# A change to a kernel

A Trainium2 kernel in raw Bass for eight cores. Each change is traced through the code before it is run; then its result is given, and at the end why.

## The inputs

From the reference program:

~~~python
kernel_name = 'mk_rec_standalone_d1_rec_r8_981db7'
_drawn_inputs = setup_inputs
def setup_inputs(seed: int=0):
    np.random.seed(seed)
    _w = jnp.asarray
    def _rec_inputs():
        import jax
        import jax.numpy as jnp
        _rk = jax.random.key(seed)
        r_query = -9.80646e-05 + 1.00041 * jax.random.normal(jax.random.fold_in(_rk, 1), (2048, 128), jnp.float32)
        r_keys = -9.97791e-05 + 0.999858 * jax.random.normal(jax.random.fold_in(_rk, 2), (2048, 200, 128), jnp.float32)
        r_mask = jax.random.randint(jax.random.fold_in(_rk, 3), (2048, 200), 0, 2, jnp.int32)
        return (r_query, r_keys, r_mask)
    r_query, r_keys, r_mask = _rec_inputs()
    def _L0_rec_setup():
        import jax, jax.numpy as jnp
        import numpy as np
        EMBED_DIM = 128
        HIDDEN_DIM = 64
        BATCH = 512
        SEQ_LEN = 200
        NEG_INF = -1000000000.0
        key = jax.random.key(seed)
        ks = jax.random.split(key, 9)
        d, h = (EMBED_DIM, HIDDEN_DIM)
        query = jax.random.normal(ks[0], (BATCH, d), dtype=jnp.float32)
        keys = jax.random.normal(ks[1], (BATCH, SEQ_LEN, d), dtype=jnp.float32)
        mask = jax.random.randint(ks[2], (BATCH, SEQ_LEN), 0, 2, dtype=jnp.int32)
        s1 = 1.0 / np.sqrt(4 * d)
        s2 = 1.0 / np.sqrt(h)
        W1 = jax.random.uniform(ks[3], (4 * d, h), jnp.float32, -s1, s1)
        b1 = jax.random.uniform(ks[4], (h,), jnp.float32, -s1, s1)
        W2 = jax.random.uniform(ks[5], (h, h), jnp.float32, -s2, s2)
        b2 = jax.random.uniform(ks[6], (h,), jnp.float32, -s2, s2)
        W3 = jax.random.uniform(ks[7], (h, 1), jnp.float32, -s2, s2)
        b3 = jax.random.uniform(ks[8], (1,), jnp.float32, -s2, s2)
        return {'query': query, 'keys': keys, 'mask': mask, 'W1': W1, 'b1': b1, 'W2': W2, 'b2': b2, 'W3': W3, 'b3': b3}
    _L0_rec_all = _L0_rec_setup()
    _L0_rec_in = {k: v for k, v in _L0_rec_all.items() if k in ('W1', 'b1', 'W2', 'b2', 'W3', 'b3')}
    del _L0_rec_all
    return {'r_query': r_query, 'r_keys': r_keys, 'r_mask': r_mask, 'L0_rec_W1': _L0_rec_in['W1'], 'L0_rec_b1': _L0_rec_in['b1'], 'L0_rec_W2': _L0_rec_in['W2'], 'L0_rec_b2': _L0_rec_in['b2'], 'L0_rec_W3': _L0_rec_in['W3'], 'L0_rec_b3': _L0_rec_in['b3']}
def setup_inputs(seed=0):
    import zlib
    import numpy as np
    out = dict(_drawn_inputs(seed))
    spreads = {}
    factors = {'L0_rec_b1': 8.0, 'L0_rec_b2': 2.989}
    for name, (base, spread) in spreads.items():
        noise = np.random.default_rng([zlib.crc32(name.encode()), seed]).standard_normal(out[name].shape)
        drawn = base * np.exp(spread * noise) if base else spread * noise
        out[name] = jnp.asarray(drawn.astype(out[name].dtype))
    for name, factor in factors.items():
        out[name] = (out[name] * factor).astype(out[name].dtype)
    return out
~~~

## The kernel

This version passes the check below.

~~~python
from contextlib import ExitStack
import numpy as np
import concourse.bass as bass
import concourse.mybir as mybir
from concourse.alu_op_type import AluOpType as ALU
F32 = mybir.dt.float32
BF16 = mybir.dt.bfloat16
I32 = mybir.dt.int32
U8 = mybir.dt.uint8
ACT = mybir.ActivationFunctionType
AX = mybir.AxisListType
P = 128
NCORES = 8
NEG_INF = -1000000000.0
B, S, D, H = 2048 // NCORES, 200, 128, 64
CB = 16
NCH = B // CB
STEP = CB // 2
NSTEP = B // STEP
QT = 2 * S
RING = 7
MASK_AFTER = 5
PIECES = [(0, 0, 4), (0, 4, 8), (0, 8, 12), (0, 12, 16), (1, 0, 8), (1, 8, 16), (2, 0, 8), (2, 8, 16)]
PARTS = 3
QUADS, R4 = 4, 4
W1_AT, QT_AT, EARLY = 0, 4 * H, 4 * H + B
W2_AT = EARLY
W3_AT, B1_AT, B2_AT, B3_AT = (W2_AT + H + n for n in range(4))
SEL_AT = B3_AT + 1
NOT0_AT, IS2_AT = SEL_AT + R4, SEL_AT + R4 + 1
PARAMS = IS2_AT + 1
WE_ROWS = 88
WE_EARLY, WE_START = 32, 60
BURST = 2
BANKS = 4
JUNK = 4
WARM = 7
OUT_PARTS = 2
SOFTMAX_OPS = [[[0], [1], []], [[2], [3], [4]], [[5, 6], [], []]]
def l3_step(n):
    return 2 * n + 3
def broadcast_plan():
    units = [(n, u, q) for n in range(NCH) for u in range(2) for q in range(QUADS)]
    plan, place = [], 0
    while sum(map(len, plan)) < len(units):
        done = sum(map(len, plan))
        plan.append([k for k in range(done, min(done + BURST, len(units)))
                     if place >= 2 * l3_step(units[k][0]) + len(SOFTMAX_OPS) + (units[k][0] < NCH - 1)])
        place += 1
    return units, plan
UNITS, PLAN = broadcast_plan()
LAST_STEP = (len(PLAN) + 1) // 2
def units_at(t, place):
    return PLAN[2 * t + place] if 0 <= 2 * t + place < len(PLAN) else []
def row_of(k, j):
    _, u, q = UNITS[k]
    return STEP * (q // 2) + 4 * j + 2 * u + q % 2
HELPED = [110, 112, 114, 116, 118, 121, 123]
def helped_at(t, place):
    return [k for k in units_at(t, place) if k in HELPED]
def summed_through(k):
    return 2 * (k + 1 - sum(x <= k for x in HELPED))
def bank_plan():
    plan, last = {}, {bank: None for bank in range(BANKS)}
    def take(use):
        bank = next(iter(last))
        plan[use] = bank, last.pop(bank)
        last[bank] = use
    for t in range(LAST_STEP):
        if t == NSTEP + 1:
            last = {**{BANKS + j: None for j in range(2)}, **last}
        for n in range(NCH):
            if t == l3_step(n):
                take(("scores", n))
        for k in units_at(t, 0) + units_at(t, 1):
            take(("unit", k))
    return plan
BANK = bank_plan()
def build_program():
    nc = bass.Bass("TRN2", target_bir_lowering=False)
    keys = nc.dram_tensor("keys", (NCH, D, CB * S), F32, kind="ExternalInput").ap()
    params = nc.dram_tensor("params", (P, PARAMS), F32, kind="ExternalInput").ap()
    mask = nc.dram_tensor("mask", (QUADS * R4 * PARTS, NCH, S), I32, kind="ExternalInput").ap()
    out = nc.dram_tensor("out", (D, B), F32, kind="ExternalOutput").ap()
    with ExitStack() as ctx:
        def sb(name, shape, dt=F32):
            return ctx.enter_context(nc.sbuf_tensor(name, shape, dt))
        def ps(name):
            return ctx.enter_context(nc.psum_tensor(name, [P, 512], F32))
        def sem(name):
            return ctx.enter_context(nc.semaphore(name))
        ring = sb("ring", [P, RING, CB * S])
        we = sb("we", [P, B, H])
        par = sb("par", [P, PARAMS])
        mask_sb = sb("mask_sb", [P, NCH, S], I32)
        dropped = sb("dropped", [P, NCH, S], U8)
        w_key = sb("w_key", [P, H])
        w_query = sb("w_query", [P, H])
        w3_sb = sb("w3_sb", [P, 2, 32])
        warm = sb("warm", [P, 512], BF16)
        sel = sb("sel", [P, R4, P], BF16)
        neg = sb("neg", [P, S])
        bias1 = sb("bias1", [P, B // 2])
        h1 = sb("h1", [P, 2, 2, QT])
        h2 = sb("h2", [P, 2, 2, 2, QT])
        sc = sb("sc", [P, 2, S])
        pr = sb("pr", [P, 2, S])
        nmax = sb("nmax", [P, 2])
        rsum = sb("rsum", [P, 2])
        rinv = sb("rinv", [P, 2])
        high = sb("high", [P, S], BF16)
        rest = sb("rest", [P, S])
        middle = sb("middle", [P, S], BF16)
        parts = sb("parts", [P, 2, S], BF16)
        help_prob = [h1[:, x, 0, :] for x in range(2)]
        help_prod = [h1[:, x, 1, :] for x in range(2)]
        junk = sb("junk", [P, JUNK, S])
        out_t = sb("out_t", [P, B])
        w4 = par[:, W1_AT + 3 * H:W1_AT + 4 * H]
        q_t = par[:, QT_AT:QT_AT + B]
        w2 = par[:, W2_AT:W2_AT + H]
        ps_1 = [ps("ps_10"), ps("ps_11")]
        ps_2 = [ps("ps_20"), ps("ps_21")]
        ps_b = [ps(f"ps_b{i}") for i in range(BANKS)] + ps_1
        early_loaded = sem("early_loaded")
        params_loaded = sem("params_loaded")
        mask_loaded = sem("mask_loaded")
        first_keys = [sem(f"first_keys{i}") for i in range(len(PIECES))]
        keys_loaded = [sem(f"keys_loaded{i}") for i in range(RING)]
        w1_ready = sem("w1_ready")
        w1_copied = sem("w1_copied")
        qw_done = sem("qw_done")
        bias1_ready = sem("bias1_ready")
        cleared = sem("cleared")
        warm_ready = sem("warm_ready")
        mask_cleared = sem("mask_cleared")
        w3_ready = sem("w3_ready")
        sel_ready = sem("sel_ready")
        mask_ready = sem("mask_ready")
        we_rows = sem("we_rows")
        we_slice = sem("we_slice")
        l1_done = sem("l1_done")
        relu1_done = sem("relu1_done")
        l2_done = sem("l2_done")
        relu2_done = sem("relu2_done")
        l3_done = sem("l3_done")
        scores_copied = sem("scores_copied")
        masked = sem("masked")
        max_ready = sem("max_ready")
        exp_done = sem("exp_done")
        split = sem("split")
        parts_ready = sem("parts_ready")
        bc_done = sem("bc_done")
        rows_summed = sem("rows_summed")
        help_copied = sem("help_copied")
        help_product = sem("help_product")
        help_summed = sem("help_summed")
        stored = sem("stored")
        block = ctx.enter_context(nc.Block())
        @block.sync
        def _(sp):
            sp.dma_start(par[:, 0:EARLY], params[:, 0:EARLY]).then_inc(early_loaded, 16)
            for i, (n, i0, i1) in enumerate(PIECES):
                sp.dma_start(ring[:, n, i0 * S:i1 * S], keys[n][:, i0 * S:i1 * S]).then_inc(first_keys[i], 16)
                if i == MASK_AFTER:
                    sp.wait_ge(mask_cleared, 1)
                    for q in range(QUADS):
                        sp.dma_start(mask_sb[32 * q:32 * q + R4 * PARTS, :, :],
                                     mask[q * R4 * PARTS:(q + 1) * R4 * PARTS]).then_inc(mask_loaded, 16)
            for n in range(PIECES[-1][0] + 1, NCH):
                if n >= RING:
                    sp.wait_ge(rows_summed, CB * (n - RING + 1))
                sp.dma_start(ring[:, n % RING, :], keys[n]).then_inc(keys_loaded[n % RING], 16)
            for part in range(OUT_PARTS):
                rows = slice(part * B // OUT_PARTS, (part + 1) * B // OUT_PARTS)
                sp.wait_ge(rows_summed, summed_through(rows.stop // 2 - 1))
                if rows.stop == B:
                    sp.wait_ge(help_summed, 2 * len(HELPED))
                sp.dma_start(out[:, rows], out_t[:, rows]).then_inc(stored, 16)
            sp.wait_ge(stored, 16 * OUT_PARTS)
        @block.gpsimd
        def _(pool):
            nc.gpsimd.memset(w3_sb[:, :, :], 0.0).then_inc(cleared, 1)
            nc.gpsimd.memset(neg[:, :], NEG_INF).then_inc(cleared, 1)
            nc.gpsimd.memset(mask_sb[:, :, :], 0).then_inc(mask_cleared, 1)
            pool.wait_ge(params_loaded, 16)
            nc.gpsimd.tensor_copy(sel[:, :, :], par[:, SEL_AT:SEL_AT + R4].unsqueeze(2).to_broadcast([P, R4, P])
                                  ).then_inc(sel_ready, 1)
            pool.wait_ge(w1_ready, 2)
            for h in range(H):
                ins = nc.gpsimd.tensor_scalar(we[:, WE_ROWS:, h], q_t[:, WE_ROWS:], w4[:, h:h + 1], w_key[:, h:h + 1],
                                              ALU.mult, ALU.add)
            ins.then_inc(we_slice, 1)
            for x, k in enumerate(HELPED):
                n = UNITS[k][0]
                pool.wait_ge(help_copied, x + 1)
                for j in range(2):
                    if x >= 2:
                        pool.wait_ge(help_summed, 2 * (x - 2) + j + 1)
                    i = row_of(k, j)
                    nc.gpsimd.tensor_tensor(help_prod[x % 2][:, j * S:(j + 1) * S], help_prob[x % 2][:, j * S:(j + 1) * S],
                                            ring[:, n % RING, i * S:(i + 1) * S], ALU.mult).then_inc(help_product, 1)
        @block.scalar
        def _(act):
            act.dma_start(par[:, EARLY:], params[:, EARLY:]).then_inc(params_loaded, 16)
            act.wait_ge(params_loaded, 16)
            act.wait_ge(qw_done, 1)
            nc.scalar.activation(bias1[:, :], ps_2[0][:, 0:B // 2], ACT.Identity,
                                 bias=par[:, B1_AT:B1_AT + 1]).then_inc(bias1_ready, 1)
            act.wait_ge(bias1_ready, 1)
            def relu1(t, j):
                k = 2 * t + j
                act.wait_ge(l1_done, k + 1)
                if t >= 2:
                    act.wait_ge(l2_done, 2 * (t - 1))
                for u in range(2):
                    ins = nc.scalar.activation(h1[:, t % 2, j, u * S:(u + 1) * S], ps_1[k % 2][:, u * S:(u + 1) * S],
                                               ACT.Relu, bias=bias1[:, 2 * k + u:2 * k + u + 1])
                ins.then_inc(relu1_done, 1)
            def relu2(t, half):
                n = t // 2
                act.wait_ge(l2_done, 2 * t + half + 1)
                if n >= 2:
                    act.wait_ge(l3_done, n - 1)
                nc.scalar.activation(h2[:, n % 2, t % 2, half, :], ps_2[half][:, 0:QT], ACT.Relu,
                                     bias=par[:, B2_AT:B2_AT + 1]).then_inc(relu2_done, 1)
            def copy_scores(n):
                act.wait_ge(l3_done, n + 1)
                if n >= 2:
                    act.wait_ge(exp_done, n - 1)
                nc.scalar.activation(sc[:, n % 2, :], ps_b[BANK["scores", n][0]][:, 0:S], ACT.Identity,
                                     bias=par[:, B3_AT:B3_AT + 1]).then_inc(scores_copied, 1)
            def exps(n):
                act.wait_ge(max_ready, n + 1)
                nc.scalar.activation(pr[:, n % 2, :], sc[:, n % 2, :], ACT.Exp, bias=nmax[:, n % 2:n % 2 + 1],
                                     accum_out=rsum[:, n % 2:n % 2 + 1]).then_inc(exp_done, 1)
            def help_copy(k):
                x = HELPED.index(k)
                act.wait_ge(bc_done, k + 1)
                if x >= 2:
                    act.wait_ge(help_product, 2 * (x - 1))
                nc.scalar.copy(help_prob[x % 2], ps_b[BANK["unit", k][0]][:, 0:QT]).then_inc(help_copied, 1)
            def help_sum(k):
                x = HELPED.index(k)
                for j in range(2):
                    act.wait_ge(help_product, 2 * x + j + 1)
                    r = CB * UNITS[k][0] + row_of(k, j)
                    product = help_prod[x % 2][:, j * S:(j + 1) * S]
                    nc.scalar.activation(product, product, ACT.Copy,
                                         accum_out=out_t[:, r:r + 1]).then_inc(help_summed, 1)
            for t in range(LAST_STEP + 1):
                if t < NSTEP:
                    relu1(t, 0)
                for n in range(NCH):
                    if t == l3_step(n):
                        copy_scores(n)
                if t < NSTEP:
                    relu1(t, 1)
                for k in helped_at(t, 0):
                    help_copy(k)
                for n in range(NCH):
                    if t == l3_step(n):
                        exps(n)
                if 1 <= t <= NSTEP:
                    for half in range(2):
                        relu2(t - 1, half)
                for k in helped_at(t - 1, 1):
                    help_sum(k)
                for k in helped_at(t, 1):
                    help_copy(k)
                for k in helped_at(t, 0):
                    help_sum(k)
        @block.tensor
        def _(pe):
            pe.wait_ge(warm_ready, 1)
            for _ in range(WARM):
                pe.matmul(ps_b[0][:, :], warm[:, 0:P], warm[:, :], start=True, stop=True)
            pe.wait_ge(w1_ready, 2)
            for half in range(2):
                mm = pe.matmul(ps_2[0][half * H:(half + 1) * H, 0:B // 2], w_query[:, :], q_t[:, half:B:2],
                               start=True, stop=True)
            mm.then_inc(qw_done, 1)
            pe.wait_ge(params_loaded, 16)
            def layer1(t, j):
                k, n = 2 * t + j, t // 2
                i0 = 4 * k % CB
                if n <= PIECES[-1][0]:
                    for i, piece in enumerate(PIECES):
                        if piece[:2] == (n, i0):
                            pe.wait_ge(first_keys[i], 16)
                elif i0 == 0:
                    pe.wait_ge(keys_loaded[n % RING], 16 * (n // RING + (n % RING > PIECES[-1][0])))
                if 4 * k < WE_ROWS:
                    pe.wait_ge(we_rows, k + 1)
                elif 4 * k == WE_ROWS:
                    pe.wait_ge(we_slice, 1)
                if k >= 2:
                    pe.wait_ge(relu1_done, k - 1)
                for u in range(2):
                    for half in range(2):
                        r = 4 * k + 2 * u + half
                        i = r % CB
                        mm = pe.matmul(ps_1[k % 2][half * H:(half + 1) * H, u * S:(u + 1) * S], we[:, r, :],
                                       ring[:, n % RING, i * S:(i + 1) * S], start=True, stop=True)
                mm.then_inc(l1_done, 1)
            def layer2(t):
                pe.wait_ge(relu1_done, 2 * t + 2)
                for half in range(2):
                    if t >= 1:
                        pe.wait_ge(relu2_done, 2 * (t - 1) + half + 1)
                    for j in range(2):
                        mm = pe.matmul(ps_2[half][j * H:(j + 1) * H, 0:QT], w2[half * H:(half + 1) * H, :],
                                       h1[half * H:(half + 1) * H, t % 2, j, :], start=True, stop=True)
                    mm.then_inc(l2_done, 1)
            def free_bank(use, number):
                bank, former = BANK[use, number]
                if former and former[0] == "scores":
                    pe.wait_ge(scores_copied, former[1] + 1)
                elif former and former[1] in HELPED:
                    pe.wait_ge(help_copied, HELPED.index(former[1]) + 1)
                elif former:
                    pe.wait_ge(rows_summed, summed_through(former[1]))
                return ps_b[bank]
            def layer3(n):
                pe.wait_ge(relu2_done, 4 * (n + 1))
                if n == 0:
                    pe.wait_ge(w3_ready, 1)
                bank = free_bank("scores", n)
                for u in range(2):
                    for q in range(QUADS):
                        mm = pe.matmul(bank[32 * q:32 * (q + 1), 0:S], w3_sb[:, u, :],
                                       h2[:, n % 2, q // 2, q % 2, u * S:(u + 1) * S], start=u == 0, stop=u == 1)
                mm.then_inc(l3_done, 1)
            def broadcast(units):
                for k in units:
                    if k == 0:
                        pe.wait_ge(sel_ready, 1)
                    pe.wait_ge(parts_ready, UNITS[k][0] + 1)
                    free_bank("unit", k)
                for j in range(2):
                    for k in units:
                        n, u, q = UNITS[k]
                        mm = pe.matmul(ps_b[BANK["unit", k][0]][:, j * S:(j + 1) * S],
                                       sel[32 * q:32 * (q + 1), 2 * u + j, :], parts[32 * q:32 * (q + 1), n % 2, :],
                                       start=True, stop=True)
                        if j == 1:
                            mm.then_inc(bc_done, 1)
            for t in range(LAST_STEP):
                if t < NSTEP:
                    layer1(t, 0)
                for n in range(NCH):
                    if t == l3_step(n):
                        layer3(n)
                if t < NSTEP:
                    layer1(t, 1)
                broadcast(units_at(t, 0))
                if 1 <= t <= NSTEP:
                    layer2(t - 1)
                broadcast(units_at(t, 1))
        @block.vector
        def _(dve):
            nc.vector.memset(warm[:, :], 0.0).then_inc(warm_ready, 1)
            dve.wait_ge(early_loaded, 16)
            w1 = [par[:, W1_AT + n * H:W1_AT + (n + 1) * H] for n in range(4)]
            w_key_ps = ps_b[BANKS - 1][:, 0:H]
            nc.vector.tensor_tensor(w_key_ps, w1[1], w1[2], ALU.subtract).then_inc(w1_copied, 1)
            nc.vector.tensor_tensor(w_query[:, :], w1[0], w1[2], ALU.add).then_inc(w1_ready, 1)
            nc.vector.tensor_tensor(w_key[:, :], w1[1], w1[2], ALU.subtract).then_inc(w1_ready, 1)
            dve.wait_ge(w1_copied, 1)
            def weights(k):
                for r in range(4 * k, 4 * k + 4):
                    ins = nc.vector.scalar_tensor_tensor(out=we[:, r, :], in0=w4, scalar=q_t[:, r:r + 1],
                                                         in1=w_key_ps if 4 * k < WE_EARLY else w_key[:, :],
                                                         op0=ALU.mult, op1=ALU.add)
                ins.then_inc(we_rows, 1)
            for k in range(WE_EARLY // 4):
                weights(k)
            dve.wait_ge(params_loaded, 16)
            dve.wait_ge(cleared, 2)
            for u in range(2):
                for j in range(2):
                    ins = nc.vector.tensor_copy(w3_sb[j * H:(j + 1) * H, u, 2 * u + j:2 * u + j + R4 * (PARTS - 1) + 1:R4],
                                                par[j * H:(j + 1) * H, W3_AT:W3_AT + 1].to_broadcast([H, PARTS]))
            ins.then_inc(w3_ready, 1)
            def convert_mask(n0, n1):
                dve.wait_ge(mask_loaded, 16 * QUADS)
                nc.vector.tensor_scalar(dropped[:, n0:n1, :], mask_sb[:, n0:n1, :], 0, None,
                                        ALU.is_equal).then_inc(mask_ready, 1)
            dve.wait_ge(w1_ready, 2)
            for k in range(WE_EARLY // 4, WE_START // 4):
                weights(k)
            convert_mask(0, 2)
            later = {3: [(weights, 15), (weights, 16)], 4: [(weights, 17), (weights, 18)],
                     5: [(convert_mask, 2, 5), (weights, 19)], 6: [(weights, 20), (weights, 21)],
                     9: [(convert_mask, 5, 9)], 13: [(convert_mask, 9, NCH)]}
            converted = [1, 1, 2, 2, 2, 3, 3, 3, 3] + [4] * (NCH - 9)
            def softmax(n, op):
                b = n % 2
                if op == 0:
                    dve.wait_ge(scores_copied, n + 1)
                    dve.wait_ge(mask_ready, converted[n])
                    nc.vector.copy_predicated(sc[:, b, :], dropped[:, n, :], neg[:, :]).then_inc(masked, 1)
                elif op == 1:
                    dve.wait_ge(masked, n + 1)
                    nc.vector.tensor_reduce(nmax[:, b:b + 1], sc[:, b, :], AX.X, ALU.max, negate=True).then_inc(max_ready, 1)
                elif op == 2:
                    dve.wait_ge(exp_done, n + 1)
                    nc.vector.reciprocal(rinv[:, b:b + 1], rsum[:, b:b + 1]).then_inc(split, 1)
                elif op == 3:
                    dve.wait_ge(split, 4 * n + 1)
                    nc.vector.tensor_scalar(high[:, :], pr[:, b, :], rinv[:, b:b + 1], par[:, NOT0_AT:NOT0_AT + 1],
                                            ALU.mult, ALU.mult).then_inc(split, 1)
                elif op == 4:
                    dve.wait_ge(split, 4 * n + 2)
                    nc.vector.scalar_tensor_tensor(out=rest[:, :], in0=pr[:, b, :], scalar=rinv[:, b:b + 1],
                                                   in1=high[:, :], op0=ALU.mult, op1=ALU.add).then_inc(split, 1)
                elif op == 5:
                    dve.wait_ge(split, 4 * n + 3)
                    nc.vector.tensor_scalar(middle[:, :], rest[:, :], par[:, IS2_AT:IS2_AT + 1], None, ALU.mult).then_inc(split, 1)
                else:
                    dve.wait_ge(split, 4 * n + 4)
                    nc.vector.tensor_tensor(parts[:, b, :], rest[:, :], middle[:, :], ALU.add).then_inc(parts_ready, 1)
            def sum_rows(k):
                n = UNITS[k][0]
                bank = ps_b[BANK["unit", k][0]]
                dve.wait_ge(bc_done, k + 1)
                for j in range(2):
                    m = summed_through(k) - 2 + j
                    i = row_of(k, j)
                    if m >= JUNK:
                        dve.wait_ge(rows_summed, m - JUNK + 1)
                    nc.vector.scalar_tensor_tensor(
                        out=junk[:, m % JUNK, :], in0=ring[:, n % RING, i * S:(i + 1) * S],
                        scalar=1.0, in1=bank[:, j * S:(j + 1) * S], op0=ALU.mult, op1=ALU.mult,
                        accum_out=out_t[:, CB * n + i:CB * n + i + 1]).then_inc(rows_summed, 1)
            def softmax_at(place, x):
                for n in range(NCH):
                    since = place - 2 * l3_step(n)
                    for op in SOFTMAX_OPS[since][x] if 0 <= since < len(SOFTMAX_OPS) else []:
                        softmax(n, op)
            for t in range(LAST_STEP):
                for place in range(2):
                    ks = units_at(t, place)
                    for x in range(BURST + 1):
                        softmax_at(2 * t + place, x)
                        if x < len(ks) and ks[x] not in HELPED:
                            sum_rows(ks[x])
                for work, *args in later.get(t, []):
                    work(*args)
    return nc
def kernel(r_query, r_keys, r_mask, L0_rec_W1, L0_rec_b1, L0_rec_W2, L0_rec_b2, L0_rec_W3, L0_rec_b3):
    from concourse.bass_utils import run_bass_kernel_spmd
    query, keys, mask = (np.asarray(a) for a in (r_query, r_keys, r_mask))
    w1, b1, w2, b2, w3, b3 = (np.asarray(a) for a in (L0_rec_W1, L0_rec_b1, L0_rec_W2, L0_rec_b2, L0_rec_W3, L0_rec_b3))
    place = np.arange(P) % 32
    sel = ((place[:, None] % R4 == np.arange(R4)) & (place[:, None] < R4 * PARTS)).astype(np.float32)
    not0 = np.where(place >= R4, -1.0, 0.0).astype(np.float32)[:, None]
    is2 = np.where(place >= 2 * R4, -1.0, 0.0).astype(np.float32)[:, None]
    w1_cols = w1.reshape(4, D, H).transpose(1, 0, 2).reshape(D, 4 * H)
    twice = [np.concatenate([a, a], axis=0) for a in (w2, w3.reshape(H, 1), b1.reshape(H, 1), b2.reshape(H, 1))]
    b3_col = np.repeat(b3.reshape(1, 1), P, axis=0)
    in_maps = []
    for core in range(NCORES):
        rows = slice(core * B, (core + 1) * B)
        keys_t = np.ascontiguousarray(keys[rows].reshape(NCH, CB, S, D).transpose(0, 3, 1, 2)).reshape(NCH, D, CB * S)
        params = np.concatenate([w1_cols, query[rows].T, *twice, b3_col, sel, not0, is2], axis=1)
        m = mask[rows].reshape(NCH, 2, 2, 2, 2, S).transpose(1, 4, 3, 2, 0, 5).reshape(QUADS, 1, R4, NCH, S)
        m = np.concatenate([m] * PARTS, axis=1).reshape(QUADS * PARTS * R4, NCH, S)
        in_maps.append({"keys": keys_t, "params": np.ascontiguousarray(params),
                        "mask": np.ascontiguousarray(m)})
    nc = build_program()
    res = run_bass_kernel_spmd(nc, in_maps, core_ids=list(range(NCORES)))
    return np.concatenate([res.results[core]["out"].T for core in range(NCORES)], axis=0)
~~~

## The check

Each version is built for the chip and then run in the instruction-level simulator with its race detector on. The run must end, and the outputs must be finite and agree with the reference within bounds. A version can fail by a data race, a semaphore race, a deadlock, NaN or inf, wrong values, a read of memory that it has not written, or a refusal by the build. The simulator fills memory that was never written with NaN and refuses most reads of bytes that still belong to an earlier tile.

## Change 1, to the kernel above

~~~diff
--- before.py
+++ after.py
@@ -23,6 +23,7 @@
 PIECES = [(0, 0, 4), (0, 4, 8), (0, 8, 12), (0, 12, 16), (1, 0, 8), (1, 8, 16), (2, 0, 8), (2, 8, 16)]
 PARTS = 3
 QUADS, R4 = 4, 4
+QUAD_ORDER = (0, 2, 1, 3)
 W1_AT, QT_AT, EARLY = 0, 4 * H, 4 * H + B
 W2_AT = EARLY
 W3_AT, B1_AT, B2_AT, B3_AT = (W2_AT + H + n for n in range(4))
@@ -40,7 +41,7 @@
 def l3_step(n):
     return 2 * n + 3
 def broadcast_plan():
-    units = [(n, u, q) for n in range(NCH) for u in range(2) for q in range(QUADS)]
+    units = [(n, u, q) for n in range(NCH) for u in range(2) for q in QUAD_ORDER]
     plan, place = [], 0
     while sum(map(len, plan)) < len(units):
         done = sum(map(len, plan))
@@ -98,7 +99,7 @@
         w_query = sb("w_query", [P, H])
         w3_sb = sb("w3_sb", [P, 2, 32])
         warm = sb("warm", [P, 512], BF16)
-        sel = sb("sel", [P, R4, P], BF16)
+        sel = sb("sel", [P, 2, R4, H], BF16)
         neg = sb("neg", [P, S])
         bias1 = sb("bias1", [P, B // 2])
         h1 = sb("h1", [P, 2, 2, QT])
@@ -135,6 +136,7 @@
         warm_ready = sem("warm_ready")
         mask_cleared = sem("mask_cleared")
         w3_ready = sem("w3_ready")
+        sel_cleared = sem("sel_cleared")
         sel_ready = sem("sel_ready")
         mask_ready = sem("mask_ready")
         we_rows = sem("we_rows")
@@ -182,10 +184,20 @@
         def _(pool):
             nc.gpsimd.memset(w3_sb[:, :, :], 0.0).then_inc(cleared, 1)
             nc.gpsimd.memset(neg[:, :], NEG_INF).then_inc(cleared, 1)
+            nc.gpsimd.memset(sel[:, :, :, :], 0.0).then_inc(sel_cleared, 1)
             nc.gpsimd.memset(mask_sb[:, :, :], 0).then_inc(mask_cleared, 1)
             pool.wait_ge(params_loaded, 16)
-            nc.gpsimd.tensor_copy(sel[:, :, :], par[:, SEL_AT:SEL_AT + R4].unsqueeze(2).to_broadcast([P, R4, P])
-                                  ).then_inc(sel_ready, 1)
+            pool.wait_ge(sel_cleared, 1)
+            pool.wait_ge(mask_cleared, 1)
+            pool.wait_ge(cleared, 2)
+            for q in range(QUADS):
+                if q:
+                    pool.wait_ge(sel_ready, q)
+                rows = slice(32 * q, 32 * (q + 1))
+                nc.gpsimd.tensor_copy(sel[rows, q % 2, :, :],
+                                      par[rows, SEL_AT:SEL_AT + R4].unsqueeze(2).to_broadcast([32, R4, H])
+                                      ).then_inc(sel_ready, 1)
+            pool.wait_ge(sel_ready, QUADS)
             pool.wait_ge(w1_ready, 2)
             for h in range(H):
                 ins = nc.gpsimd.tensor_scalar(we[:, WE_ROWS:, h], q_t[:, WE_ROWS:], w4[:, h:h + 1], w_key[:, h:h + 1],
@@ -334,15 +346,17 @@
             def broadcast(units):
                 for k in units:
                     if k == 0:
-                        pe.wait_ge(sel_ready, 1)
+                        pe.wait_ge(sel_ready, QUADS)
                     pe.wait_ge(parts_ready, UNITS[k][0] + 1)
                     free_bank("unit", k)
                 for j in range(2):
                     for k in units:
                         n, u, q = UNITS[k]
-                        mm = pe.matmul(ps_b[BANK["unit", k][0]][:, j * S:(j + 1) * S],
-                                       sel[32 * q:32 * (q + 1), 2 * u + j, :], parts[32 * q:32 * (q + 1), n % 2, :],
-                                       start=True, stop=True)
+                        pair = slice(64 * (q // 2), 64 * (q // 2 + 1))
+                        for half in range(2):
+                            mm = pe.matmul(ps_b[BANK["unit", k][0]][half * H:(half + 1) * H, j * S:(j + 1) * S],
+                                           sel[pair, q % 2, 2 * u + j, :], parts[pair, n % 2, :],
+                                           start=True, stop=True)
                         if j == 1:
                             mm.then_inc(bc_done, 1)
             for t in range(LAST_STEP):
~~~

### Trace

1. Hunks in order.
   - New constant `QUAD_ORDER = (0, 2, 1, 3)`.
   - `broadcast_plan` lists units as `for q in QUAD_ORDER`. This touches UNITS, PLAN, BANK, `row_of` and HELPED.
   - `sel` goes from [P, R4, P] to [P, 2, R4, H], BF16.
   - New semaphore `sel_cleared`.
   - GpSimd gets a memset of `sel`, three waits, four 32-partition copies in place of one, and waits on `sel_ready`.
   - PE `broadcast` waits `sel_ready` 4. Each unit and j now has two matmuls of K=64, M=64 in place of one of K=32, M=128.

2. Space and index shapes. Old `sel` is 4*128*2 = 1024 bytes per partition; new is 2*4*64*2 = 1024. There is no growth. Among the printed lines, `sel` is used only in the pool block and `broadcast`, and both index it with the new shape.

3. Reordering of units. `row_of` gives `STEP * (q // 2) + 4 * j + 2 * u + q % 2`, with u and q read from UNITS[k].
   - k=0 is (0,0,0): rows 0 and 4. k=1 is (0,0,2): rows 8 and 12. k=2 is (0,0,1): rows 1 and 5. k=3 is (0,0,3): rows 9 and 13. u=1 adds 2.
   - All sixteen rows appear once per chunk.
   - Do the counts still hold? `n = UNITS[k][0]` remains k // 8. The plan condition reads only `units[k][0]`, so PLAN and BANK are the same as before.
   - Ring refill at n=15 waits `rows_summed` 16*9 = 144, which is units 0..71 and chunks 0..8. The smallest HELPED is 110, so all of those units are counted.
   - The first output DMA waits for `summed_through(63)` = 128, which is chunks 0..7.
   - Helped units take their columns through `row_of` in both `help_sum` and the pool product, and DVE skips exactly those k. Columns of `out_t` stay disjoint.

4. The memset of `sel`. Do the copies run over it unordered? The Trainium skill's GPSIMD page warns that consecutive Pool instructions are not a barrier between the eight cores. Here `pool.wait_ge(sel_cleared, 1)` stands between the memset and every copy. The waits on `mask_cleared` 1 and `cleared` 2 concern earlier memsets on the same queue, so they can always be met.

5. The four copies. For q = 0, 1, 2, 3 the rows are 0:32, 32:64, 64:96, 96:128 and the slot is q % 2 = 0, 1, 0, 1.
   - Output is `sel[rows, q % 2, :, :]`, shape [32, 4, 64]. Input is `par[rows, SEL_AT:SEL_AT + R4]` broadcast to [32, 4, 64]. Shapes match, both operands are in SBUF, start partitions are multiples of 32, and the dtype conversion fp32 to bf16 was there before.
   - `par` in those columns is loaded by the ACT DMA, and `pool.wait_ge(params_loaded, 16)` precedes.
   - The loop waits `sel_ready` at q = 1, 2, 3 after exactly that many increments, then at 4. Only the pool increments it, one copy at a time, so each wait has one meeting. No cycle arises, since the pool waits for its own issued work.

6. PE start. `pe.wait_ge(sel_ready, QUADS)` demands 4, after all copies. The zero regions of `sel` come from the memset, which the pool waited for before the first copy, so they are ordered too. Every byte of `sel` is written before PE reads it.

7. Values. For unit q, `pair` is partitions 64*(q//2) to +64 and the slot is q % 2.
   - q=2: partitions 64:128, slot 0. Rows 64:96 hold the selector and 96:128 hold zero. q=1: partitions 0:64, slot 1. Rows 0:32 are zero and 32:64 hold the selector. Each picks quadrant q only.
   - Could the zero rows meet NaN in `parts`? Op 6 writes `parts[:, b, :]` on all 128 partitions. Rows 12..31 of each quadrant come from zero columns of `w3_sb`, so `sc` there is b3. `mask_sb` was memset to 0 there, so `copy_predicated` replaces them with -1e9; the exponent argument is then 0, `rsum` is 200 and the probability is finite. The first twelve rows carry real softmax values. Zero times finite adds nothing.
   - Output halves: `half * H` covers partitions 0:64 and 64:128 with the same 64-column selector of ones, so all 128 rows get the same broadcast sum of three bf16 parts. The result matches the old one.

8. Matmul legality and tiling. The stationary operand is [64, 64], the moving one [64, 200], the output [64, 200] fp32 starting at partition 0 or 64. Start partitions 0 and 64 fit 64-wide tiles; both `sel[pair]` and `parts[pair]` start on the same partition. j=1 ends at column 400, inside one 2 KiB bank.

9. PSUM row-tile collisions. The Trainium skill's PSUM page says different column tiles may write one bank at the same time, but different row tiles may not.
   - First burst: k=0 uses row tile 0, k=1 row tile 64. Every unit's four matmuls come from a single row tile, so its two halves differ only in column tile.
   - Do the two units share a bank? `take` pops the oldest bank and appends it at the end, so consecutive takes give distinct banks. Chunks have eight units, so bursts of two never split oddly; the pairs are always (0,2) and (1,3), different row tiles in different banks.
   - A bank's next user passes `free_bank`, which waits for the reader of the former unit or scores; that reader itself waited for `bc_done`. The first uses after warm-up have no such wait. Warm matmuls write bank 0 with K=128 long before, and `layer1` waits and layer-2 exchanges through ACT separate them from the first broadcast.
   - Bank 3 also held `w_key_ps`. DVE's last read of it precedes its softmax work, and `parts_ready` orders the PE behind that.

10. Accumulate flags. Each matmul has start and stop set. The j=1 start clears bits of the bank's quadrants but not data, so columns 0:200 survive. Half 1 touches other quadrants. Nothing accumulates over more than one matmul.

11. `bc_done`. The increment sits after the `half` loop, on the half-1 matmul of j=1, once per unit. Matmuls complete in program order by the Trainium skill's TensorE page, so half 0 and j=0 are complete too. No further matmul of that unit follows the increment, so DVE or ACT reading that bank does not meet PE. Counts run 1..128 as before.

12. Reuse of `parts`. Chunk n+2 overwrites slot n % 2 at op 6. Before that, DVE has done `sum_rows` for chunk n, waiting `bc_done`. For n=13, unit 110 is helped but unit 111 is not, and DVE waits `bc_done` 112 for it. The wider 64-partition read lies inside that same matmul span, so it is covered.

13. Weighing. No fault was found. The riskiest access is the widened read of `parts[pair]` with `sel[pair, q % 2, ...]`, where a stray NaN or an uncleared selector row would spoil sums. It is closed by the full-partition write in op 6, by `pool.wait_ge(sel_cleared, 1)` and by `pe.wait_ge(sel_ready, QUADS)`. The forecast is a pass.

Verdict before the run: it passes the check (chance of passing: 94 in 100).

### Result

The version passed the check. It also gave the right result on a Trainium2 chip.

## Why change 1 passed

A near version failed with a data race:

~~~text
RaceCondition: Serialization hazard (Pool instruction with Q7 core 2 writing SBUF partitions 32-47 then Pool instruction with Q7 core 0 writing SBUF partitions 32-47): the earlier instruction is Pool instruction #8 and engine Pool is only synchronized with Pool instructions through #7 when the current instruction issues; two Q7 cores both reading, or both writing, the same 16 SBUF partitions at the same time can corrupt data and hang the Pool engine (seen on trn2 hardware). Make the Pool engine wait for the earlier instruction's completion before it issues the current one.
Earlier instruction:
[cut]
~~~

From that version to this one:

~~~diff
--- before.py
+++ after.py
@@ -189,9 +189,14 @@
             pool.wait_ge(params_loaded, 16)
             pool.wait_ge(sel_cleared, 1)
+            pool.wait_ge(mask_cleared, 1)
+            pool.wait_ge(cleared, 2)
             for q in range(QUADS):
+                if q:
+                    pool.wait_ge(sel_ready, q)
                 rows = slice(32 * q, 32 * (q + 1))
                 nc.gpsimd.tensor_copy(sel[rows, q % 2, :, :],
                                       par[rows, SEL_AT:SEL_AT + R4].unsqueeze(2).to_broadcast([32, R4, H])
                                       ).then_inc(sel_ready, 1)
+            pool.wait_ge(sel_ready, QUADS)
             pool.wait_ge(w1_ready, 2)
             for h in range(H):
~~~

The rule comes from the message: two Q7 cores must not both write, or both read, the same 16 SBUF partitions at the same time. Which core serves a partition depends on the operand's start partition. In the kernel before the change every Pool operand starts at partition 0, so partitions 32-47 always belong to core 2.

The new loop breaks that. At q=1, `rows` starts at 32, so core 0 writes partitions 32-47. Of Pool's own instructions, the near version waited only for the `sel` memset, through `sel_cleared`, which matches synchronization "through #7". Instruction #8, with core 2 on 32-47, is then `memset(mask_sb[:, :, :], 0)`: it is the only Pool instruction between the `sel` memset and the copies, and the copy at q=0 stays on partitions 0-31. The printed message is cut before it names the pair. The buffers differ, but the 16 partitions are the same.

`pool.wait_ge(mask_cleared, 1)` holds the copies until that memset completes. The mirror case follows the loop: the `tensor_scalar` on `we[:, WE_ROWS:, h]` starts at partition 0 and puts core 2 back on 32-47. The wait on `w1_ready` comes from DVE and does not cover the copies; `pool.wait_ge(sel_ready, QUADS)` does. Dropping only that last wait was not run. The four copies touch disjoint partitions, so the waits inside the loop are not what the quoted hazard requires.

The trace in hindsight. The outcome was reached without the deciding rule. Step 4 read the GPSIMD warning as a data ordering between the `sel` memset and the copies. It dismissed the `mask_cleared` and `cleared` waits with "so they can always be met", and step 5 tested the `sel_ready` waits only for one meeting each and for deadlock. Neither asked which core serves partitions 32-47 once an operand starts at 32. Step 13 then ranked the PE read as riskiest.

One clause is false, without effect on the verdict: step 9 says that the reader of a freed bank had waited for `bc_done`, but the reader of a scores bank, `copy_scores`, waits for `l3_done`. The recounts hold: 144 is units 0..71, and `summed_through(63)` is 128. The passing result agrees with steps 7 to 9 on values, operand legality and bank use.

To carry over. When a full-partition Pool instruction is split into copies starting at other partitions, check that Pool waits for completion of each neighbouring Pool instruction that puts a different Q7 core on the same 16 partitions, both reading or both writing, even in another buffer, both before and after the split.
